# A change to a kernel

A Trainium2 kernel in raw Bass. Each change is traced through the code before it is run; then its result is given, and at the end why.

## The inputs

From the reference program:

~~~python
kernel_name = 'mk_audio_tower_d2_tok_audfeat768_r4_44afe1'
~~~

The reference program's inputs, by name, type and shape:

~~~text
x: float32 [64, 64, 192]
L0_tok_Wq: float32 [8, 16]
L0_tok_bq: float32 [8]
L0_tok_Wkv: float32 [16, 16]
L0_tok_bkv: float32 [8]
L0_attn_ln_w: float32 [192]
L0_attn_ln_b: float32 [192]
L0_attn_W_in: float32 [192, 1030]
L0_attn_conv_w: float32 [640, 1, 4]
L0_attn_conv_b: float32 [640]
L0_attn_A_log: float32 [6]
L0_attn_D: float32 [6]
L0_attn_dt_bias: float32 [6]
L0_attn_norm_w: float32 [384]
L0_attn_W_out: float32 [384, 192]
L0_ffn_w_fc: float32 [192, 6144]
L0_ffn_w_proj: float32 [6144, 192]
L0_ffn_w_gate: float32 [192, 8]
L1_attn_W_qkv: float32 [192, 576]
L1_attn_b_qkv: float32 [576]
L1_ffn_Wg: float32 [3, 192]
L1_ffn_W1: float32 [3, 192, 768]
L1_ffn_b1: float32 [3, 768]
L1_ffn_W2: float32 [3, 768, 192]
L1_ffn_b2: float32 [3, 192]
~~~

## The kernel

This version passes the check below. Parts that the changes do not touch are left out, as marked.

~~~python
from contextlib import ExitStack
from dataclasses import dataclass
from typing import Callable
import concourse.bass as bass
import math
import numpy as np
from concourse import mybir
F32 = mybir.dt.float32
BF16 = mybir.dt.bfloat16
F16 = mybir.dt.float16
F32R = mybir.dt.float32r
I32 = mybir.dt.int32
# ... lines 13 to 16 left out
P = 128
BLK = 32
D = 192
HD = 96
LEFT = D - 128
N_TOK = 2048
TILES = N_TOK // P
FR, FR2 = 16, 8
NH, HP = 6, 64
DI = NH * HP
# ... lines 27 to 30 left out
SB = 512
HID = 768
HC = HID // P
E1, E2 = 8, 3
# ... lines 35 to 38 left out
QKV = 3 * D + 1 + 2 * E2
# ... lines 40 to 43 left out
    decay = np.where(same32 & (diff >= 0), np.float32(0.99) ** np.maximum(diff, 0).astype(np.float32), 0) / np.sqrt(np.float32(D))
# ... lines 45 to 80 left out
        self.k, self.odd, self.i = k, odd, k * 2 + odd
def pipelined(eng, n, stages, depth, straight=False, steps=2):
    first = depth + 1
    first += (n - first) % steps
    def step(t, turn=0):
        for lag, stage in stages:
            i = t - lag
            if 0 <= i and (i < n or not isinstance(turn, int)):
                stage(Tile(turn * (steps // 2) + i // 2, i % 2))
    if straight or first >= n:
        for t in range(n + depth - 1):
            step(t)
        return
    for t in range(first):
        step(t)
    with eng.Fori(0, (n - first) // steps) as turn:
        for t in range(first, first + steps):
            step(t, turn)
    for t in range(n, n + depth - 1):
        step(t)
# ... lines 101 to 103 left out
def need_alone(eng, m, *counts):
    counts = [(sem, value if isinstance(value, int) else eng.snap(value)) for sem, value in counts]
    if not all(isinstance(value, int) for _, value in counts):
# ... lines 107 to 112 stand in the diff
def build(nc, dram):
    with ExitStack() as ctx:
        def sb(name, shape, dt=F32):
            return ctx.enter_context(nc.sbuf_tensor(name, shape, dt))
        m = Memory(nc, ctx, sb)
        ps = ctx.enter_context(nc.psum_tensor("psum", [P, 8, 512], F32))
        banks = [ps[:, n, :] for n in range(8)]
# ... lines 120 to 129 left out
        with ExitStack() as late:
            w = ExpertMemory(nc, late)
            with ExitStack() as first:
                w.hold_first(nc, first)
# ... lines 134 to 148 stand in the diff
        @block.sync
        def _(sp):
            run.sync(sp)
        @block.gpsimd
        def _(pool):
# ... lines 154 to 156 left out
        def _(pe):
# ... lines 158 to 160 left out
        def _(act):
# ... lines 162 to 164 left out
        def _(dve):
            routed.vector(dve)
            run.vector(dve)
class Memory:
    def __init__(self, nc, ctx, sb):
        table, at = constant_table()
        places, width = param_places()
# ... lines 172 to 185 left out
        self.w_qkv = sb("w_qkv", [HD + 1, 2, QKV])
# ... lines 187 to 197 left out
        self.score_slot = sb("score_by_slot", [P, T2])
        self.out_row = sb("out_row", [P, T2], U32)
# ... lines 200 to 204 left out
        self.w_qkv_loaded = ctx.enter_context(nc.semaphore("w_qkv_loaded"))
        self.qkv_zeroed = ctx.enter_context(nc.semaphore("qkv_zeroed"))
        self.wg_loaded = ctx.enter_context(nc.semaphore("wg_loaded"))
class Placed:
    def __init__(self, nc, at):
        self.nc, self.at = nc, at
    def __call__(self, name, shape, dt=F32):
        t = self.nc.alloc_sbuf_tensor_at(name, shape, dt, offset=self.at)
        self.at += -(-4 * math.prod(shape[1:]) // 32) * 32
        return t
STACK_LOADS = 4
E1_EARLY = 5
LOAD_AT = (4, 12, 20)
def load_stacked(sp, to, rows, n_exp, loaded):
    to = to.rearrange("p (e c h) -> p e c h", e=n_exp, c=2)
    rows = rows.rearrange("p (e c h) -> p e c h", e=n_exp, c=2)
    over = P - HD
    sp.dma_start(to[0:HD, :, 0, :], rows[:, :, 0, :]).then_inc(loaded, 16)
    sp.dma_start(to[HD:P, :, 0, :], rows[0:over, :, 1, :]).then_inc(loaded, 16)
    for top in (0, LEFT):
        sp.dma_start(to[top:top + LEFT, :, 1, :], rows[over:HD, :, 1, :]).then_inc(loaded, 16)
# ... lines 226 to 241 stand in the diff
        self.w1_high = place("w1_high", [P, E2 * 2 * HID], F32R)
        self.w2 = place("w2", [P, E2 * HC * D])
        self.b2 = place("b2", [P, E2 * D])
        self.b1 = place("b1_rows", [HD, per_part])
        self.b1_high = place("b1_high", [HD, per_part])
        self.b1_low = place("b1_low", [HD, per_part])
class SsmMemory:
    def __init__(self, nc, ctx):
        def sb(name, shape):
            return ctx.enter_context(nc.sbuf_tensor(name, shape, F32))
# ... lines 252 to 254 left out
    def hold_inputs(self, m):
        self.arena = m.w_fc_high
        split = 4 * N_TOK
        self.ut_parts = self.arena[0:HD + 1, 0:split].rearrange("p (w h n) -> p w h n", w=2, h=2)
        self.w_parts = self.arena[0:HD + 1, split:].rearrange("p (w h n) -> p w h n", w=2, h=2)
    def semaphore(self, name):
        self.semaphores.append(self.nc.alloc_semaphore(name))
        return self.semaphores[-1]
def merge_frames(nc, dram, m, s, banks):
    with ExitStack() as ctx:
        def sb(name, shape, dt=F32):
            return ctx.enter_context(nc.sbuf_tensor(name, shape, dt))
        def sem(name):
            return s.semaphore(name)
# ... lines 269 to 335 left out
                nc.tensor.transpose(ps_wv, wv_sel[:, :], c["ident"]).then_inc(wv_mm, 1)
# ... lines 337 to 357 left out
                    nc.tensor.transpose(ps_pt, pn[:, t.odd, :], c["ident"]).then_inc(pt_mm, 1)
# ... lines 359 to 389 left out
                        last = nc.tensor.transpose(ps_u[:, ch, :], u[:, t.odd, ch * HD:(ch + 1) * HD], c["ident"])
# ... lines 391 to 541 left out
def project_in(nc, dram, m, s, banks):
    with ExitStack() as ctx:
        def sb(name, shape, dt=F32):
            return ctx.enter_context(nc.sbuf_tensor(name, shape, dt))
        def sem(name):
            return s.semaphore(name)
# ... lines 548 to 555 left out
        proj, gate_out, tap3, taps, conv_silu = (sem(n) for n in ("projected", "gate_ready", "last_tap_done", "taps_done", "conv_ready"))
# ... lines 557 to 559 left out
        with nc.Block() as block:
            @block.tensor
            def _(pe):
                def superblock(j):
                    for kind, c, ch in chunks:
# ... lines 565 to 569 left out
                        for half, w, u in terms:
                            k = HD + 1 if half == 0 and u == 0 else HD
                            last = nc.tensor.matmul(bank_of[kind][c][:, :], s.w_parts[0:k, w, half, ch * P:(ch + 1) * P], s.ut_parts[0:k, u, half, bass.ds(j * SB, SB)],
                                                    start=(half, w, u) == terms[0], stop=(half, w, u) == terms[-1])
                        last.then_inc(proj, 1)
# ... lines 575 to 580 stand in the diff
                act.wait_ge(mag_done, 1)
                act.activation(ex[:, :], mag[:, :], ACT.Exp, scale=-1.0).then_inc(exp_done, 1)
                act.wait_ge(one_done, 1)
# ... lines 584 to 592 left out
                def silu(j, c):
                    act.wait_ge(taps, 3 * (5 * j + c + 1))
# ... lines 595 to 616 left out
            def _(dve):
# ... lines 618 to 647 left out
def state_space(nc, dram, m, s, ps):
    with ExitStack() as ctx:
        def sb(name, shape, dt=F32):
            return ctx.enter_context(nc.sbuf_tensor(name, shape, dt))
        def sem(name):
            return s.semaphore(name)
# ... lines 654 to 658 left out
        place = Placed(nc, m.parts_at + 4 * E1_EARLY * 2 * HID)
        mix = place("mix", [P, 2, NH, 4, BLK])
        xt = place("x_dt", [P, 2, DI])
# ... lines 662 to 691 left out
        with nc.Block() as block:
            @block.sync
            def _(sp):
# ... lines 695 to 697 left out
                def store(t):
                    sp.wait_ge(xf_done, t.i + 1)
                    sp.dma_start(dram["x1"][bass.ds(t.i * P, P), :], xf[:, t.odd, :]).then_inc(row_sent[t.odd], 16)
                pipelined(sp, TILES, [(8, store), (0, copy_tile)], 12)
                for sent in row_sent:
# ... lines 703 to 708 stand in the diff
                    pe.wait_ge(upto_done, t.i + 1)
                    need(pe, exp_done, t.i)
                    nc.tensor.matmul(ps_d, c["after"], a_upto[:, t.odd, :, :].rearrange("p h t -> p (h t)"), start=True, stop=True).then_inc(d_mm, 1)
# ... lines 712 to 716 left out
                        last = nc.tensor.transpose(ps_x[:, ch * P:(ch + 1) * P], xb[:, t.odd, ch, :], c["ident"])
# ... lines 718 to 735 left out
                    nc.tensor.matmul(ps_q[t.odd], sqs[:, t.odd, 1, :], c["ones"][:, 0:1], start=True, stop=True).then_inc(q_mm, 1)
                def turn(t):
# ... lines 738 to 740 left out
                        last = nc.tensor.transpose(ps_u[:, ch, :], xf[:, t.odd, ch * HD:(ch + 1) * HD], c["ident"])
# ... lines 742 to 769 left out
                def high_weights(t):
                    e = t.i - 6
                    if 0 <= e < E1_EARLY:
                        of_one = slice(e * 2 * HID, (e + 1) * 2 * HID)
                        act.activation(m.w_fc_high[:, of_one], m.w_fc[:, of_one], ACT.Identity).then_inc(m.w_fc_high_ready, 1)
# ... lines 775 to 876 left out
def pair_dispatch(nc, m, banks, w, ctx, room):
    def sb(name, shape, dt=F32):
        return ctx.enter_context(nc.sbuf_tensor(f"{name}_pairs", shape, dt))
    def sem(name):
        return ctx.enter_context(nc.semaphore(f"{name}_pairs"))
    c = m.c
    cols = 2 * TILES
    last = cols - 1
# ... lines 885 to 887 left out
    part = sb("tiles_part", [P, E1])
# ... lines 889 to 891 left out
    place = sb("places", [P, E1, cols])
# ... lines 893 to 901 left out
    zeroed, turned, one_hot_set, step, counted, gate_exp, in_tile_set, token_in_tile_set, row_set, in_row_set, far_squared, far_set, tokens_mm, tokens_set, experts_set = (sem(n) for n in (
        "zeroed", "narrow_constants", "one_hot_set", "step", "counted", "gate_exp", "in_tile_set", "token_in_tile_set", "row_set", "in_row_set", "squared", "last_rows_set",
        "tokens_product", "tokens_set", "experts_set"))
# ... lines 905 to 915 stand in the diff
                pe.wait_ge(far_set, 1)
            elif a % chunk == 0:
# ... lines 918 to 929 stand in the diff
                squared = act.activation(in_row[:, a, :], c["iota"], ACT.Square, bias=at[:, 2, a:a + 1])
            squared.then_inc(far_squared, 1)
# ... lines 932 to 942 stand in the diff
            done[0] += 1
            ins.then_inc(step, 1)
            dve.wait_ge(step, done[0])
        nc.vector.tensor_tensor(one_hot[:, :, :], m.pick[:, :].unsqueeze(1).to_broadcast([P, E1, cols]),
# ... lines 947 to 950 left out
        dve.wait_ge(zeroed, 2)
        nc.vector.tensor_tensor(own[:, :], run[:, 1:, last], run[:, 0:E1, last], ALU.subtract).then_inc(one_hot_set, 1)
# ... lines 953 to 987 left out
        nc.vector.tensor_scalar(m.expert1[:, :], expert_f[:, :], float(E1 - 1), None, ALU.min).then_inc(experts_set, 1)
        dve.wait_ge(gate_exp, 1)
        then(nc.vector.tensor_scalar(m.gate[:, :, 0], m.gate[:, :, 1], 1.0, None, ALU.add))
# ... lines 991 to 997 stand in the diff
        return ctx.enter_context(nc.semaphore(f"{name}_sequences"))
    c = m.c
    NS, UNITS = N_TOK // BLK, P // BLK
    col = sb("columns", [NS, 8])
    high, low_pick, slot, tile_part, tile, group, total, score = (col[:, n:n + 1] for n in range(8))
# ... lines 1003 to 1007 left out
    part = sb("tiles_part", [NS, 3, E2])
# ... lines 1009 to 1013 left out
    averaged, below, exp_done, zeroed, step, one_hot_set, counted, spread_set, spread_mm, tokens_set, experts_set, rows_set = (sem(n) for n in (
        "averaged", "below_best", "exp_ready", "zeroed", "step", "one_hot_set", "counted", "spread_set", "spread_product", "tokens_set", "experts_set", "rows_set"))
    ps_z, ps_before, ps_total = banks[0][0:NS, 0:E2], banks[1][0:NS, 0:E2], banks[2][0:NS, 0:E2]
    ps_row = banks[3][:, 0:3 * T2].rearrange("p (w t) -> p w t", w=3)
    def tensor(pe):
        of_seq = m.logits2[:, :].rearrange("p (s e) -> p s e", e=E2)
        for e in range(E2):
            last = nc.tensor.matmul(ps_z[:, e:e + 1], of_seq[:, :, e], c["ones"][:, 0:1], start=True, stop=True)
        last.then_inc(averaged, 1)
        pe.wait_ge(one_hot_set, 1)
        nc.tensor.matmul(ps_total, m.ones16[0:NS, 0:NS], one_hot[:, :], start=True, stop=True).then_inc(counted, 1)
# ... lines 1025 to 1030 stand in the diff
    def gpsimd(pool):
        nc.gpsimd.memset(tiles[:, 0:1], 0.0).then_inc(zeroed, 1)
    def vector(dve):
        done = [0]
        def then(ins):
            done[0] += 1
            ins.then_inc(step, 1)
            dve.wait_ge(step, done[0])
        dve.wait_ge(averaged, 1)
        then(nc.vector.reduce_max(high, ps_z, AX_X))
        nc.vector.tensor_scalar(less[:, 0, :], ps_z, high, None, ALU.subtract).then_inc(below, 1)
# ... lines 1042 to 1060 left out
        nc.vector.tensor_scalar(in_tile[:, 2, :], c["iota"][0:NS, 0:T2], tile, score, ALU.is_equal, ALU.mult).then_inc(spread_set, 1)
# ... lines 1062 to 1067 left out
        nc.vector.tensor_tensor(m.out_row[:, :], row_f[:, 1, :], row_f[:, 0, :], ALU.add)
        nc.vector.tensor_copy(m.score_slot[:, :], ps_row[:, 2, :]).then_inc(rows_set, 1)
        then(nc.vector.tensor_tensor(ended[:, :, :], c["iota"][0:NS, 0:T2].unsqueeze(2).to_broadcast([NS, T2, E2]),
# ... lines 1071 to 1078 stand in the diff
    terms = [(REST, HIGH, 0, P), (FIRST, LOW, 0, P), (ONES, LOW, 1, LEFT + 2) if biased else (STACK, LOW, 1, P), (FIRST, HIGH, 0, P), (STACK, HIGH, 1, P)]
    pieces = [(512, HID - 512), (0, 512)]
    at_once = 4
    def sb(name, shape, dt=F32):
        return ctx.enter_context(nc.sbuf_tensor(f"{name}_{tag}", shape, dt))
    def sem(name):
        return ctx.enter_context(nc.semaphore(f"{name}_{tag}"))
    c = m.c
    x = sb("rows_in", [P, 2, D + LEFT])
    xt = sb("rows_turned", [P, 2, 4, P], F32R)
# ... lines 1089 to 1091 left out
    warm = sb("gelu_warm", [P, 1])
# ... lines 1093 to 1095 left out
    if merge:
        h_rows, score_slot, out_row = merge
# ... lines 1098 to 1104 left out
    ps_t = [ps[:, 3, :], ps[:, 4, 0:256]]
# ... lines 1106 to 1125 left out
    def gpsimd(pool):
        def gather(t):
            need(pool, x_mm, t.i - 1)
            nc.gpsimd.indirect_dma_start(out=x[:, t.odd, 0:D], out_offset=None, in_=src,
                                         in_offset=bass.IndirectOffsetOnAxis(ap=tile_token[:, t.i:t.i + 1], axis=0)).then_inc(x_in[t.odd], 16)
            if merge:
                nc.gpsimd.indirect_dma_start(out=h[:, t.i, :], out_offset=None, in_=h_rows,
                                             in_offset=bass.IndirectOffsetOnAxis(ap=tile_token[:, t.i:t.i + 1], axis=0)).then_inc(x_in[t.odd], 16)
        def scatter(t):
            if t.i == 0:
                pool.wait_ge(routed.rows_set, 1)
# ... lines 1137 to 1139 left out
        pool.wait_ge(routed.tokens_set, 1)
        pipelined(pool, n_tiles, [(0, gather)] + ([(4, scatter)] if merge else []), 5 if merge else 1, straight=True)
    def tensor(pe):
# ... lines 1143 to 1148 stand in the diff
            need(pe, x_low, 2 * t.i)
            nc.tensor.transpose(ps_x[:, 0, :], x[:, t.odd, 0:P], c["ident"])
            nc.tensor.transpose(ps_x[:, 1, :], x[:, t.odd, P:2 * P], c["ident"]).then_inc(x_mm, 1)
        taken = {}
        def take_experts(first):
            some = range(first, min(first + at_once, n_tiles))
            _, values = nc.values_load_multi_w_load_instructions(tile_expert[0:1, some.start:some.stop], (mybir.EngineType.PE,), min_val=0, max_val=n_exp - 1,
                                                                   skip_runtime_bounds_check_because="the dispatch keeps it between 0 and the last expert")
# ... lines 1157 to 1165 stand in the diff
            for at, width in pieces:
                for x_part, w_part, block_of, k in terms:
                    last = nc.tensor.matmul(ps_h[t.odd][:, at:at + width], xt[0:k, t.odd, x_part, :],
                                            w_up[w_part][0:k, bass.ds((e * 2 + block_of) * HID + at, width)],
# ... lines 1170 to 1175 left out
                last = nc.tensor.transpose(ps_t[ch // 4][:, (ch % 4) * P:(ch % 4 + 1) * P], hid[:, t.odd, ch * P:(ch + 1) * P], c["ident"])
# ... lines 1177 to 1189 left out
        pipelined(pe, n_tiles, [(4, down), (3, turn_hidden), (2, up), (1, turn_rows)], 5, straight=True)
# ... lines 1191 to 1202 left out
        pipelined(act, n_tiles, [(2, activate), (1, take_rows)], 5, steps=4)
    def vector(dve):
        def low_weights(e):
            dve.wait_ge(m.w_fc_high_ready, e + 1)
            nc.vector.tensor_tensor(split.of_expert(m.w_fc_low, e), split.of_expert(m.w_fc, e), split.of_expert(m.w_fc_high, e), ALU.subtract).then_inc(split.low_ready, 1)
# ... lines 1208 to 1251 left out
def linear_attention(nc, dram, m, weights, ps):
    with ExitStack() as ctx:
        def sb(name, shape, dt=F32):
            return ctx.enter_context(nc.sbuf_tensor(name, shape, dt))
        def sem(name):
            return ctx.enter_context(nc.semaphore(name))
        c = m.c
        R, AHEAD, A_TO_B = D + 1, 4, 5
# ... lines 1260 to 1265 left out
        xn = sb("xn", [P, 2, D])
        xt = sb("rows_turned3", [HD + 1, 2, 2, P])
# ... lines 1268 to 1296 stand in the diff
            "folded_query_product", "value_product", "folded_query_out", "value_out", "gate_columns_out", "score2_product", "weights_ready", "attended2", "h4_ready",
            "sums_b", "mean_var_b", "shift_b", "xn_b_ready", "logits2_out"))
        def row(i):
            return m.h[:, i, 0:D]
        def of_expert(t, e):
            return t[:, e * 2 * HID:(e + 1) * 2 * HID]
        def slots(t):
            return slice(0 if t.i < TILES else 1, 2 if t.i >= A_TO_B else 1)
        with nc.Block() as block:
            @block.sync
            def _(sp):
                def store(t):
                    sp.wait_ge(xn_b, t.i + 1)
                    sp.dma_start(dram["x2"][t.i * P:(t.i + 1) * P, :], xn[:, t.odd, :]).then_inc(row_sent[t.odd], 16)
                def store_h(t):
                    sp.wait_ge(h4, t.i + 1)
                    sp.dma_start(dram["h4"][t.i * P:(t.i + 1) * P, :], row(t.i)).then_inc(h_sent, 16)
                over = HD // E2
                for e in range(E2):
                    bias = dram["w1"][HD:HD + 1, e * 2 * HID:e * 2 * HID + HID].rearrange("a (q j) -> (a q) j", q=over)
                    sp.dma_start(weights.b1[e * over:(e + 1) * over, :], bias).then_inc(b1_loaded, 16)
                def place_bias(t):
# ... lines 1319 to 1325 stand in the diff
                                             values[e * over:(e + 1) * over, :]).then_inc(b1_placed, 16)
                def load_next(t):
# ... lines 1328 to 1331 left out
                    if e < E2:
                        of_one = slice(e * HC * D, (e + 1) * HC * D)
                        sp.dma_start(weights.w2[:, of_one], dram["w2"][:, of_one]).then_inc(weights.w2_loaded, 16)
                    else:
                        sp.dma_start(weights.b2[:, :], dram["b2"].to_broadcast([P, E2 * D])).then_inc(weights.w2_loaded, 16)
# ... lines 1337 to 1342 left out
            def _(pool):
# ... lines 1344 to 1349 left out
                def roots(t):
# ... lines 1351 to 1353 left out
                    need(pool, h4, t.i - 7)
                    need(pool, xn_b, t.i - A_TO_B - 7)
                    need(pool, l_out, t.i - A_TO_B - 7)
                    nc.gpsimd.tensor_tensor(rstd[:, t.i % 8, at], ve[:, t.odd, at], c["minus_half"].to_broadcast([P, at.stop - at.start]), ALU.pow).then_inc(roots_done, 1)
# ... lines 1358 to 1382 stand in the diff
                def add_second(t):
                    dve.wait_ge(first_added, t.i + 1)
                    nc.vector.scalar_tensor_tensor(row(t.i), y[:, t.i % AHEAD, 1, :], m.gate[:, t.i, 1:2], row(t.i), ALU.mult, ALU.add).then_inc(h3, 1)
                def sum_a(t):
                    dve.wait_ge(h3, t.i + 1)
                    nc.vector.bn_stats(st[:, t.odd, 0, :], row(t.i)).then_inc(sums_a, 1)
                def moments_a(t):
# ... lines 1390 to 1392 left out
                def decay(t):
                    dve.wait_ge(s_mm, t.i + 1)
                    need(dve, o_mm, t.i - 1)
                    nc.vector.scalar_tensor_tensor(w[:, t.odd, :], ps_s, rstd[:, t.i % 8, 0:1], c["decay"], ALU.mult, ALU.mult).then_inc(w_out, 1)
                def residual(t):
                    dve.wait_ge(o_mm, t.i + 1)
                    dve.wait_ge(tail_out, t.i + 1)
                    nc.vector.scalar_tensor_tensor(m.h[:, t.i, 0:R + E2], ps_o, rstd[:, t.i % 8, 0:1], m.h[:, t.i, 0:R + E2], ALU.mult, ALU.add).then_inc(h4, 1)
                def sum_b(t):
                    dve.wait_ge(h4, t.i + 1)
                    nc.vector.bn_stats(st[:, t.odd, 1, :], row(t.i)).then_inc(sums_b, 1)
                def moments_b(t):
# ... lines 1405 to 1407 left out
                def set_shift(t):
                    dve.wait_ge(roots_done, t.i + A_TO_B + 1)
                    need(dve, xn_b, t.i - 1)
                    nc.vector.tensor_scalar(shift[:, t.odd:t.odd + 1], mv[:, 1 - t.odd, 1, 0:1], rstd[:, (t.i + A_TO_B) % 8, 1:2], -1.0, ALU.mult, ALU.mult).then_inc(shift_set, 1)
                def set_logits(t):
                    groups = P // BLK
# ... lines 1414 to 1424 stand in the diff
                        act.wait_ge(mv_a, t.i + 1)
                    if t.i >= A_TO_B:
                        act.wait_ge(mv_b, t.i - A_TO_B + 1)
                    need(act, roots_done, t.i - 1)
                    need(act, std_set, min(t.i - 1, TILES))
                    act.activation(ve[:, t.odd, at], mv[:, t.odd, at, 1], ACT.Identity, bias=c["eps"]).then_inc(eps_done, 1)
                def deviation(t):
                    if t.i < TILES:
                        act.wait_ge(roots_done, t.i + 1)
                        act.activation(m.h[:, t.i, D:D + 1], ve[:, t.odd, 0:1], ACT.Identity, scale=rstd[:, t.i % 8, 0:1]).then_inc(std_set, 1)
                def take_turned(t):
                    if t.i < TILES:
                        act.wait_ge(t_mm, t.i + 1)
                        need(act, s_mm, t.i - 1)
                        act.activation(xt[:, t.odd, :, :], ps_t, ACT.Identity).then_inc(t_out, 1)
                def take_products(t):
                    if t.i < TILES:
                        act.wait_ge(z_mm, t.i + 1)
                        act.activation(z[:, t.odd, :, :], ps_z[t.odd], ACT.Identity).then_inc(z_out, 1)
                        act.wait_ge(v_mm, t.i + 1)
                        need(act, o_mm, t.i - 1)
                        act.activation(v[:, t.odd, :], ps_v[t.odd][:, 0:R + E2], ACT.Identity, scale=rstd[:, t.i % 8, 0:1]).then_inc(v_out, 1)
                        act.activation(m.h[:, t.i, R:R + E2], ps_v[t.odd][:, R + E2:], ACT.Identity).then_inc(tail_out, 1)
                def norm_b(t):
                    if t.i >= A_TO_B:
                        i, odd = t.i - A_TO_B, 1 - t.odd
# ... lines 1451 to 1496 stand in the diff
                    for ch, cols in enumerate(chunk_cols):
# ... lines 1498 to 1511 stand in the diff
                        last = nc.tensor.matmul(ps_v[t.odd], xt[0:k, t.odd, ch, :], m.w_qkv[0:k, ch, 2 * D:], start=ch == 0, stop=ch == 1)
                    last.then_inc(v_mm, 1)
                def score(t):
# ... lines 1515 to 1519 left out
                def attend(t):
                    pe.wait_ge(w_out, t.i + 1)
# ... lines 1522 to 1528 stand in the diff
        return np.concatenate([a, np.zeros((P - a.shape[0], n), a.dtype)]) if a.shape[0] < P else a
    wkv = v["L0_tok_Wkv"]
    rows = {
# ... lines 1532 to 1559 left out
def kernel(**inputs):
# ... lines 1561 to 1564 left out
    dram = {n: nc.dram_tensor("in_" + n, a.shape, F32, kind="ExternalInput").ap() for n, a in arrays.items()}
    for n, shape in {**OUTPUTS, **DEBUG}.items():
        dram[n] = nc.dram_tensor(n, shape, F32, kind="ExternalOutput").ap()
    for n, shape in SCRATCH.items():
        dram[n] = nc.dram_tensor(n, shape, F32, kind="Internal").ap()
# ... lines 1570 to 1572 left out
~~~

## The check

Each version is built for the chip and then run in the instruction-level simulator with its race detector on. The run must end, and the outputs must be finite and agree with the reference within bounds. A version can fail by a data race, a semaphore race, a deadlock, NaN or inf, wrong values, a read of memory that it has not written, or a refusal by the build. The simulator fills memory that was never written with NaN and refuses most reads of bytes that still belong to an earlier tile. The race detector takes semaphore waits and drains, with what follows from them, as order. Queue order serves between TensorE's matmuls and transposes, except in the row-tile case below; on another engine it does not order a compute instruction's write after an earlier compute instruction's read, whatever the distance. It also counts as data races, when nothing orders them, two engines on one PSUM bank and 32-partition quadrant, reads included; two matmuls from different row tiles of one tiling mode into one bank and quadrant; and two Pool instructions in which different Q7 cores both read or both write the same 16 partitions, the cores being counted from each operand's start partition. A wait on an engine's compute instruction covers its earlier compute instructions. Most reads of SBUF or PSUM bytes last written under another tensor's name are refused, padding included.

## Change 1, to the kernel above

~~~diff
--- before.py
+++ after.py
@@ -107,6 +107,9 @@
         eng.wait_ge(m.loaded, 16)
     for sem, value in counts:
         need(eng, sem, value)
+def stay_busy(nc, m, to, count):
+    for _ in range(count):
+        nc.tensor.transpose(to, m.c["ident"], m.c["ident"])
 def after_first(eng, sem, turn, value):
     if not (isinstance(turn, int) and turn == 0):
         eng.wait_ge(sem, value)
@@ -134,15 +137,15 @@
                 room = first.enter_context(nc.sbuf_tensor("hidden_room_1", [P, 4 * HID], F32))
                 routed = pair_dispatch(nc, m, banks, w, first, room)
                 run = experts(nc, m, ps, 1, E1, T1, first, room, m.expert1, m.token1, routed, dram["x1"], dram["y1"], [m.w_fc_high, m.w_fc_low], w.w_proj, None,
-                              ACT.Gelu_apprx_tanh, (w.w_proj_loaded, 16), split=w, dram=dram)
+                              ACT.Gelu_apprx_tanh, (w.w_proj_loaded, 16), split=w, dram=dram, parts_ready=(w.low_ready, E1))
                 dispatch_and_run(nc, routed, run)
             w.hold_second(nc, late, m)
             linear_attention(nc, dram, m, w, ps)
             with ExitStack() as second:
                 room = second.enter_context(nc.sbuf_tensor("hidden_room_2", [P, 4 * HID], F32))
-                routed = sequence_dispatch(nc, m, banks, second)
+                routed = sequence_dispatch(nc, m, banks, w, second)
                 run = experts(nc, m, ps, 2, E2, T2, second, room, m.expert2, m.token2, routed, dram["x2"], dram["out"], [w.w1_high, w.w1_low], w.w2, w.b2,
-                              ACT.Gelu, (w.w2_loaded, 16 * (E2 + 1)), merge=(dram["h4"], m.score_slot, m.out_row))
+                              ACT.Gelu, (w.w2_loaded, 16 * (E2 + 1)), merge=(dram["h4"], m.score_slot, m.out_row), parts_ready=(w.w1_low_ready, 2 * E2))
                 dispatch_and_run(nc, routed, run)
 def dispatch_and_run(nc, routed, run):
     with nc.Block() as block:
@@ -226,16 +229,22 @@
 class ExpertMemory:
     def __init__(self, nc, ctx):
         self.w_proj = ctx.enter_context(nc.sbuf_tensor("w_proj", [P, E1 * HC * D], F32))
+        self.w1_at = -(-nc.sbuf_base // 32) * 32
         self.w1_low = ctx.enter_context(nc.sbuf_tensor("w1_low", [P, E2 * 2 * HID], F32R))
         self.w1 = self.w1_low[:, :].bitcast(F32)
         self.w_proj_loaded = ctx.enter_context(nc.semaphore("w_proj_loaded"))
         self.w1_loaded = ctx.enter_context(nc.semaphore("w1_loaded"))
         self.w2_loaded = ctx.enter_context(nc.semaphore("w2_loaded"))
+        self.w1_high_ready = ctx.enter_context(nc.semaphore("w1_high_ready"))
+        self.w1_low_ready = ctx.enter_context(nc.semaphore("w1_low_ready"))
     @staticmethod
     def of_expert(t, e):
         return t[:, e * 2 * HID:(e + 1) * 2 * HID]
     def hold_first(self, nc, ctx):
         self.low_ready = ctx.enter_context(nc.semaphore("w_fc_low_ready"))
+        place = Placed(nc, self.w1_at)
+        self.w_t = place("w_qkv_turned", [HD, 3, 2, D + 1])
+        self.centre = place("centring", [HD + 1, 2, D + 1])
     def hold_second(self, nc, ctx, m):
         place = Placed(nc, m.parts_at)
         per_part = E2 * HID // HD
@@ -575,6 +584,8 @@
                 superblock(0)
                 with pe.Fori(1, N_TOK // SB) as j:
                     superblock(j)
+                pe.wait_ge(taps, 3 * (5 * (N_TOK // SB - 1) + 1))
+                stay_busy(nc, m, banks[0][:, 0:P], 56)
             @block.scalar
             def _(act):
                 act.activation(e_a[:, :], p["A_log"], ACT.Exp).then_inc(ea_done, 1)
@@ -703,6 +714,7 @@
                     sp.wait_ge(sent, 16 * TILES // 2)
             @block.tensor
             def _(pe):
+                stay_busy(nc, m, ps[:, 7, 0:P], 8)
                 pe.wait_ge(wo_ready, 3)
                 pe.wait_ge(m.w_gate_loaded, 16)
                 def decay_and_bc(t):
@@ -905,11 +917,51 @@
     flat = "p e a -> p (e a)"
     ps_before, ps_total, ps_token = banks[0][:, 0:E1], banks[1][:, 0:E1], banks[2][:, 0:T1]
     chunk = 8
+    R = D + 1
+    chunk_rows, chunk_cols = (HD, R - HD), (slice(0, R - HD), slice(HD, R))
+    centre_set, diagonal_set, centre_ready, turned_mm, turned_out, values_mm, values_out, folded_mm, folded_out, gated_mm, gated_out = (sem(n) for n in (
+        "centring_set", "centring_diagonal_set", "centring_ready", "w_qkv_turned_mm", "w_qkv_turned_out", "values_centred_mm", "values_centred", "folded_mm", "folded", "value_gate_mm", "value_gate"))
+    two = "p (c n) -> p c n"
+    ps_wt = [banks[b][0:HD, 0:2 * R].rearrange(two, c=2) for b in (3, 4, 5)]
+    ps_cv = banks[6][0:HD + 1, 0:2 * (QKV - 2 * D)].rearrange(two, c=2)
+    ps_fold = banks[7][0:HD + 1, 0:2 * R].rearrange(two, c=2)
+    ps_vg = banks[3][0:HD + 1, 0:2 * E2].rearrange(two, c=2)
+    def centre_and_turn(pe, n):
+        for ch in range(2):
+            d = slice(n * D + ch * HD, n * D + (ch + 1) * HD)
+            for part, k in enumerate(chunk_rows):
+                last = nc.tensor.matmul(ps_wt[n][:, ch, :], m.w_qkv[0:k, part, d], w.centre[0:k, part, :], start=part == 0, stop=part == 1)
+        last.then_inc(turned_mm, 1)
+    def centre_values(pe):
+        for part, cols_of in enumerate(chunk_cols):
+            for ch, k in enumerate(chunk_rows):
+                last = nc.tensor.matmul(ps_cv[:, part, :], w.centre[0:k, ch, cols_of], m.w_qkv[0:k, ch, 2 * D:], start=ch == 0, stop=ch == 1)
+        last.then_inc(values_mm, 1)
+    def fold(pe):
+        pe.wait_ge(turned_out, 2)
+        for part, cols_of in enumerate(chunk_cols):
+            for ch in range(2):
+                last = nc.tensor.matmul(ps_fold[:, part, :], w.w_t[:, 0, ch, cols_of], w.w_t[:, 1, ch, :], start=ch == 0, stop=ch == 1)
+        last.then_inc(folded_mm, 1)
+        pe.wait_ge(turned_out, 3)
+        pe.wait_ge(values_out, 1)
+        for part, cols_of in enumerate(chunk_cols):
+            for ch in range(2):
+                last = nc.tensor.matmul(ps_vg[:, part, :], w.w_t[:, 2, ch, cols_of], m.w_qkv[0:HD, ch, 3 * D + 1 + E2:], start=ch == 0, stop=ch == 1)
+        last.then_inc(gated_mm, 1)
     def tensor(pe):
+        pe.wait_ge(centre_ready, 1)
+        pe.wait_ge(m.w_qkv_loaded, 16 * 6)
+        pe.wait_ge(m.wg_loaded, 16)
+        pe.wait_ge(m.qkv_zeroed, 2)
+        centre_and_turn(pe, 0)
+        centre_and_turn(pe, 1)
         pe.wait_ge(turned, 2)
         pe.wait_ge(one_hot_set, 1)
         nc.tensor.matmul(ps_total, m.ones16[:, :], own[:, :], start=True, stop=True).then_inc(counted, 1)
         nc.tensor.matmul(ps_before, m.before16[:, :], own[:, :], start=True, stop=True).then_inc(counted, 1)
+        centre_and_turn(pe, 2)
+        centre_values(pe)
         pe.wait_ge(token_in_tile_set, 1)
         for a in range(cols):
             if a == cols - chunk:
@@ -918,12 +970,18 @@
                 pe.wait_ge(in_row_set, a // chunk + 1)
             done = nc.tensor.matmul(ps_token, in_row[:, a, :], token_in_tile[:, a, :], start=a == 0, stop=a == cols - 1)
         done.then_inc(tokens_mm, 1)
+        fold(pe)
+        pe.wait_ge(folded_out, 1)
+        pe.wait_ge(gated_out, 1)
     def scalar(act):
         act.activation(m.ones16[:, :], c["ones"], ACT.Identity).then_inc(turned, 1)
         act.activation(m.before16[:, :], c["before"], ACT.Identity).then_inc(turned, 1)
         act.activation(minus_iota[:, :], c["iota"], ACT.Identity, scale=-1.0).then_inc(turned, 1)
         act.wait_ge(step, 1)
         act.activation(m.gate[:, :, 1], m.gate[:, :, 1], ACT.Exp).then_inc(gate_exp, 1)
+        for n in range(2):
+            act.wait_ge(turned_mm, n + 1)
+            act.activation(w.w_t[:, n, :, :], ps_wt[n], ACT.Identity).then_inc(turned_out, 1)
         def mark_last_rows():
             act.wait_ge(row_set, 1)
             for a in range(cols - chunk, cols):
@@ -932,11 +990,29 @@
             act.wait_ge(far_squared, 1)
             act.activation(in_row[:, cols - chunk:, :], in_row[:, cols - chunk:, :], ACT.Relu, bias=1.0, scale=-1.0).then_inc(far_set, 1)
         mark_last_rows()
+        act.wait_ge(turned_mm, 3)
+        act.activation(w.w_t[:, 2, :, :], ps_wt[2], ACT.Identity).then_inc(turned_out, 1)
+        act.wait_ge(values_mm, 1)
+        act.activation(m.w_qkv[:, :, 2 * D:], ps_cv, ACT.Identity).then_inc(values_out, 1)
         for e in range(E1_EARLY, E1):
             act.activation(w.of_expert(m.w_fc_high, e), w.of_expert(m.w_fc, e), ACT.Identity).then_inc(m.w_fc_high_ready, 1)
+        act.wait_ge(folded_mm, 1)
+        act.activation(m.w_qkv[:, :, 0:R], ps_fold, ACT.Identity).then_inc(folded_out, 1)
+        act.wait_ge(gated_mm, 1)
+        act.activation(m.w_qkv[:, :, 3 * D + 1:3 * D + 1 + E2], ps_vg, ACT.Identity).then_inc(gated_out, 1)
     def gpsimd(pool):
         nc.gpsimd.memset(run[:, 0, last:], 0.0).then_inc(zeroed, 1)
         nc.gpsimd.memset(tiles[:, 0:1], 0.0).then_inc(zeroed, 1)
+        nc.gpsimd.memset(w.centre[:, :, 0:D], -1.0 / D).then_inc(centre_set, 1)
+        nc.gpsimd.memset(w.centre[:, :, D:R], 0.0).then_inc(centre_set, 1)
+        pool.wait_ge(zeroed, 2)
+        pool.wait_ge(centre_set, 2)
+        nc.gpsimd.memset(w.centre[HD:HD + 1, :, :], 0.0).then_inc(diagonal_set, 1)
+        for ch in range(2):
+            nc.gpsimd.tensor_scalar(w.centre[0:HD, ch, ch * HD:(ch + 1) * HD], c["ident"][0:HD, 0:HD], 1.0 / D, None, ALU.subtract).then_inc(diagonal_set, 1)
+        pool.wait_ge(diagonal_set, 3)
+        nc.gpsimd.memset(w.centre[HD:HD + 1, 1, D:R], 1.0).then_inc(centre_ready, 1)
+        pool.wait_ge(centre_ready, 1)
     def vector(dve):
         done = [0]
         def then(ins):
@@ -991,7 +1067,7 @@
         then(nc.vector.reciprocal(m.gate[:, :, 0], m.gate[:, :, 0]))
         then(nc.vector.tensor_tensor(m.gate[:, :, 1], m.gate[:, :, 1], m.gate[:, :, 0], ALU.mult))
     return Stage(tensor, scalar, gpsimd, vector, tokens_set=tokens_set, experts_set=experts_set)
-def sequence_dispatch(nc, m, banks, ctx):
+def sequence_dispatch(nc, m, banks, w, ctx):
     def sb(name, shape, dt=F32):
         return ctx.enter_context(nc.sbuf_tensor(f"{name}_sequences", shape, dt))
     def sem(name):
@@ -1025,6 +1101,7 @@
         nc.tensor.matmul(ps_before, m.before16[0:NS, 0:NS], one_hot[:, :], start=True, stop=True).then_inc(counted, 1)
         pe.wait_ge(spread_set, 4)
         nc.tensor.matmul(banks[3][:, 0:3 * T2], in_group[:, :], in_tile[:, :, :].rearrange("p w t -> p (w t)"), start=True, stop=True).then_inc(spread_mm, 1)
+        stay_busy(nc, m, banks[4][:, 0:P], 7)
     def scalar(act):
         act.wait_ge(below, 1)
         act.activation(less[:, 1, :], less[:, 0, :], ACT.Exp, accum_out=total).then_inc(exp_done, 1)
@@ -1071,8 +1148,12 @@
                                      ends[:, 1:].unsqueeze(1).to_broadcast([NS, T2, E2]), ALU.is_ge))
         then(nc.vector.reduce_sum(expert_f[:, :], ended[:, :, :], AX_X))
         nc.vector.tensor_scalar(m.expert2[0:NS, :], expert_f[:, :], float(E2 - 1), None, ALU.min).then_inc(experts_set, 1)
+        for e in range(E2):
+            low_part, high_part, whole = (w.of_expert(t, e).rearrange("p (c h) -> p c h", c=2) for t in (w.w1_low, w.w1_high, w.w1))
+            for block, k in ((0, P), (1, LEFT)):
+                nc.vector.tensor_tensor(low_part[0:k, block, :], whole[0:k, block, :], high_part[0:k, block, :], ALU.subtract).then_inc(w.w1_low_ready, 1)
     return Stage(tensor, scalar, gpsimd, vector, tokens_set=tokens_set, experts_set=experts_set, rows_set=rows_set)
-def experts(nc, m, ps, tag, n_exp, n_tiles, ctx, room, tile_expert, tile_token, routed, src, dst, w_up, w_down, b_down, gelu, down_loaded, merge=None, split=None, dram=None):
+def experts(nc, m, ps, tag, n_exp, n_tiles, ctx, room, tile_expert, tile_token, routed, src, dst, w_up, w_down, b_down, gelu, down_loaded, merge=None, split=None, dram=None, parts_ready=None):
     HIGH, LOW = 0, 1
     FIRST, STACK, REST, ONES = 0, 1, 2, 3
     biased = b_down is not None
@@ -1143,6 +1224,8 @@
         if biased:
             pe.wait_ge(ones_set, 2)
         pe.wait_ge(routed.experts_set, 1)
+        if merge:
+            stay_busy(nc, m, ps_t[0][:, 0:P], 13)
         def turn_rows(t):
             pe.wait_ge(x_twice, t.i + 1)
             need(pe, x_out, x_outs * t.i)
@@ -1157,9 +1240,14 @@
             taken.update(zip(some, values))
         take_experts(0)
         def up(t):
-            if split and isinstance(t.i, int) and t.i == 0:
-                pe.wait_ge(split.low_ready, n_exp)
+            if t.i == 0:
+                for done in (n_exp // 2, n_exp * 3 // 4) if split else ():
+                    pe.wait_ge(split.low_ready, done)
+                    stay_busy(nc, m, ps_t[0][:, 0:P], 14)
+                pe.wait_ge(*parts_ready)
             e = taken[t.i]
+            if merge and isinstance(t.i, int) and t.i == 0:
+                stay_busy(nc, m, ps_t[0][:, 0:P], 5)
             pe.wait_ge(x_out, x_outs * (t.i + 1))
             pe.wait_ge(x_low, 2 * (t.i + 1))
             need(pe, act_done, t.i - 1)
@@ -1268,29 +1356,16 @@
         z = sb("folded_queries", [HD + 1, 2, 2, P])
         v = sb("v_rows", [P, 2, R + E2])
         w = sb("weights_t", [P, 2, P])
-        w_t = sb("w_qkv_turned", [HD, 3, 2, R])
-        fold = sb("w_qk_folded", [HD + 1, 2, R])
-        warm = sb("exp_warm", [P, 1])
-        n_half = QKV // 2 + 1
-        halves = (slice(0, n_half), slice(n_half, QKV))
         chunk_rows = (HD, HD + 1)
         chunk_cols = (slice(0, HD + 1), slice(HD, R))
         ps_t = ps[0:HD + 1, 0, 0:2 * P].rearrange("p (c t) -> p c t", c=2)
         ps_z = [ps[0:HD + 1, b, 0:2 * P].rearrange("p (c t) -> p c t", c=2) for b in (1, 5)]
         ps_v = [ps[:, b, 0:R + 2 * E2] for b in (2, 6)]
         ps_s, ps_o = ps[:, 3, 0:P], ps[:, 4, 0:R + E2]
-        ps_mean = [ps[0:HD, b, 0:n_half] for b in (1, 2)]
-        ps_wt = [ps[0:HD, b, 0:2 * R].rearrange("p (c n) -> p c n", c=2) for b in (5, 6, 7)]
-        ps_fold = ps[0:HD + 1, 3, 0:2 * R].rearrange("p (c n) -> p c n", c=2)
-        ps_vg = ps[0:HD + 1, 4, 0:2 * E2].rearrange("p (c e) -> p c e", c=2)
         y_in = [sem(f"expert_rows_{n}") for n in range(AHEAD)]
-        w1_high_ready, w1_low_ready, b1_loaded, b1_high_ready, h_sent = sem("w1_high_ready"), sem("w1_low_ready"), sem("b1_loaded"), sem("b1_high_ready"), sem("h4_sent")
-        b1_placed = sem("b1_placed")
-        b1_low_ready = sem("b1_low_ready")
+        b1_loaded, b1_high_ready, b1_low_ready, b1_placed, h_sent = (sem(n) for n in ("b1_loaded", "b1_high_ready", "b1_low_ready", "b1_placed", "h4_sent"))
         bias_rows = weights.w1_low[LEFT:LEFT + 2, :].rearrange("p (e c h) -> p e c h", e=E2, c=2)
         row_sent = [sem("xn_b_sent_even"), sem("xn_b_sent_odd")]
-        mean_mm, centred, wt_mm, wt_out, fold_mm, fold_out, vg_out = (sem(n) for n in (
-            "column_mean_product", "weights_centred", "w_qkv_turned_mm", "w_qkv_turned_out", "fold_product", "fold_out", "value_gate_out"))
         (first_added, h3, sums_a, mv_a, eps_done, roots_done, std_set, t_mm, t_out, z_mm, v_mm, z_out, v_out, tail_out, s_mm, w_out, o_mm, h4,
          sums_b, mv_b, shift_set, xn_b, l_out) = (sem(n) for n in (
             "first_expert_added", "h3_ready", "sums_a", "mean_var_a", "var_eps_ab", "roots_ab", "deviation_set", "rows_turned3_mm", "rows_turned3_out",
@@ -1319,7 +1394,7 @@
                     if t.i == 2:
                         sp.wait_ge(b1_high_ready, 1)
                         sp.wait_ge(b1_low_ready, 1)
-                        sp.wait_ge(w1_low_ready, E2)
+                        sp.wait_ge(weights.w1_high_ready, E2)
                         for e in range(E2):
                             for at, values in ((0, weights.b1_high), (1, weights.b1_low)):
                                 sp.dma_start(bias_rows[at:at + 1, e, 1, :].rearrange("p (q j) -> p q j", q=over).bitcast(F32),
@@ -1358,25 +1433,10 @@
                 pipelined(pool, TILES + A_TO_B, [(0, gather), (3, roots)], 4, straight=True)
             @block.vector
             def _(dve):
-                dve.wait_ge(m.wg_loaded, 16)
-                for n, half in enumerate(halves):
-                    dve.wait_ge(mean_mm, n + 1)
-                    width = half.stop - half.start
-                    nc.vector.scalar_tensor_tensor(m.w_qkv[0:HD, :, half], ps_mean[n][:, 0:width].unsqueeze(1).to_broadcast([HD, 2, width]), -1.0 / D,
-                                                   m.w_qkv[0:HD, :, half], ALU.mult, ALU.add).then_inc(centred, 1)
-                def take_value_gate(t):
+                def low_bias(t):
                     if t.i == 0:
-                        dve.wait_ge(fold_mm, 2)
-                        for ch, k in enumerate(chunk_rows):
-                            nc.vector.tensor_copy(m.w_qkv[0:k, ch, 3 * D + 1:3 * D + 1 + E2], ps_vg[0:k, ch, :]).then_inc(vg_out, 1)
-                def low_weights(t):
-                    e = t.i
-                    if e == E2:
                         dve.wait_ge(b1_high_ready, 1)
                         nc.vector.tensor_tensor(weights.b1_low[:, :].bitcast(F32R), weights.b1[:, :], weights.b1_high[:, :], ALU.subtract).then_inc(b1_low_ready, 1)
-                    if e < E2:
-                        dve.wait_ge(w1_high_ready, e + 1)
-                        nc.vector.tensor_tensor(of_expert(weights.w1_low, e), of_expert(weights.w1, e), of_expert(weights.w1_high, e), ALU.subtract).then_inc(w1_low_ready, 1)
                 def add_first(t):
                     dve.wait_ge(y_in[t.i % AHEAD], 32 * (t.i // AHEAD + 1))
                     nc.vector.scalar_tensor_tensor(row(t.i), y[:, t.i % AHEAD, 0, :], m.gate[:, t.i, 0:1], row(t.i), ALU.mult, ALU.add).then_inc(first_added, 1)
@@ -1414,11 +1474,10 @@
                     nc.vector.scalar_tensor_tensor(m.logits2[:, t.i * groups * E2:(t.i + 1) * groups * E2].rearrange("p (g e) -> p g e", e=E2),
                                                    m.h[:, t.i, R:R + E2].unsqueeze(1).to_broadcast([P, groups, E2]), rstd[:, (t.i + A_TO_B) % 8, 1:2],
                                                    c["group_mean"].unsqueeze(2).to_broadcast([P, groups, E2]), ALU.mult, ALU.mult).then_inc(l_out, 1)
-                pipelined(dve, TILES, [(8, set_shift), (8, set_logits), (2, add_first), (6, decay), (2, add_second), (7, residual), (2, sum_a), (7, sum_b), (2, moments_a),
-                                       (7, moments_b), (2, take_value_gate), (4, low_weights)], 10, straight=True)
+                pipelined(dve, TILES, [(9, set_shift), (9, set_logits), (2, add_first), (6, decay), (2, add_second), (7, residual), (2, sum_a), (7, sum_b), (2, moments_a),
+                                       (7, moments_b), (3, low_bias)], 10, straight=True)
             @block.scalar
             def _(act):
-                act.activation(warm[:, :], c["ones"][:, 0:1], ACT.Exp)
                 def with_eps(t):
                     at = slots(t)
                     if t.i < TILES:
@@ -1451,46 +1510,15 @@
                         act.wait_ge(shift_set, i + 1)
                         need(act, row_sent[odd], 16 * (i // 2))
                         act.activation(xn[:, odd, :], row(i), ACT.Identity, bias=shift[:, odd:odd + 1], scale=rstd[:, t.i % 8, 1:2]).then_inc(xn_b, 1)
-                def high_weights(t):
-                    if t.i == 0:
-                        act.wait_ge(weights.w1_loaded, 16 * STACK_LOADS * E2)
-                    if t.i < E2:
-                        act.activation(of_expert(weights.w1_high, t.i), of_expert(weights.w1, t.i), ACT.Identity).then_inc(w1_high_ready, 1)
-                    if t.i == E2:
-                        act.wait_ge(b1_loaded, 16 * E2)
-                        act.activation(weights.b1_high[:, :].bitcast(F32R), weights.b1[:, :], ACT.Identity).then_inc(b1_high_ready, 1)
-                for n in range(3):
-                    act.wait_ge(wt_mm, n + 1)
-                    act.activation(w_t[:, n, :, :], ps_wt[n], ACT.Identity).then_inc(wt_out, 1)
-                act.wait_ge(fold_mm, 1)
-                act.activation(fold[:, :, :], ps_fold, ACT.Identity).then_inc(fold_out, 1)
-                pipelined(act, TILES + A_TO_B, [(3, with_eps), (4, take_turned), (5, take_products), (3, deviation), (4, norm_b), (3, high_weights)], 5, straight=True)
+                act.wait_ge(b1_loaded, 16 * E2)
+                act.activation(weights.b1_high[:, :].bitcast(F32R), weights.b1[:, :], ACT.Identity).then_inc(b1_high_ready, 1)
+                act.wait_ge(weights.w1_loaded, 16 * STACK_LOADS * E2)
+                for e in range(E2):
+                    act.activation(of_expert(weights.w1_high, e), of_expert(weights.w1, e), ACT.Identity).then_inc(weights.w1_high_ready, 1)
+                pipelined(act, TILES + A_TO_B, [(5, take_products), (3, with_eps), (4, take_turned), (4, norm_b), (3, deviation)], 6, straight=True)
             @block.tensor
             def _(pe):
-                pe.wait_ge(m.w_qkv_loaded, 16 * 6)
-                pe.wait_ge(m.wg_loaded, 16)
-                pe.wait_ge(m.qkv_zeroed, 2)
-                for n, half in enumerate(halves):
-                    for ch in range(2):
-                        last = nc.tensor.matmul(ps_mean[n][:, 0:half.stop - half.start], c["ones"][0:HD, 0:HD], m.w_qkv[0:HD, ch, half], start=ch == 0, stop=ch == 1)
-                    last.then_inc(mean_mm, 1)
-                pe.wait_ge(centred, 2)
-                for n in range(3):
-                    for ch in range(2):
-                        d = slice(n * D + ch * HD, n * D + (ch + 1) * HD)
-                        nc.tensor.transpose(ps_wt[n][:, ch, 0:HD], m.w_qkv[0:HD, 0, d], c["ident"][0:HD, 0:HD])
-                        last = nc.tensor.transpose(ps_wt[n][:, ch, HD:R], m.w_qkv[0:HD + 1, 1, d], c["ident"][0:HD + 1, 0:HD + 1])
-                    last.then_inc(wt_mm, 1)
-                pe.wait_ge(wt_out, 2)
-                for part in range(2):
-                    for ch in range(2):
-                        last = nc.tensor.matmul(ps_fold[:, part, :], w_t[:, 0, ch, chunk_cols[part]], w_t[:, 1, ch, :], start=ch == 0, stop=ch == 1)
-                last.then_inc(fold_mm, 1)
-                pe.wait_ge(wt_out, 3)
-                for part in range(2):
-                    for ch in range(2):
-                        last = nc.tensor.matmul(ps_vg[:, part, :], w_t[:, 2, ch, chunk_cols[part]], m.w_qkv[0:HD, ch, 3 * D + 1 + E2:], start=ch == 0, stop=ch == 1)
-                last.then_inc(fold_mm, 1)
+                stay_busy(nc, m, ps[:, 7, 0:P], 28)
                 def turn(t):
                     pe.wait_ge(std_set, t.i + 1)
                     need(pe, t_out, t.i)
@@ -1498,14 +1526,11 @@
                         last = nc.tensor.transpose(ps_t[:, ch, :], m.h[:, t.i, cols], c["ident"])
                     last.then_inc(t_mm, 1)
                 def project(t):
-                    if t.i == 0:
-                        pe.wait_ge(fold_out, 1)
-                        pe.wait_ge(vg_out, 2)
                     pe.wait_ge(t_out, t.i + 1)
                     need(pe, z_out, t.i - 1)
                     for part in range(2):
                         for ch, k in enumerate(chunk_rows):
-                            last = nc.tensor.matmul(ps_z[t.odd][:, part, :], fold[0:k, ch, chunk_cols[part]], xt[0:k, t.odd, ch, :], start=ch == 0, stop=ch == 1)
+                            last = nc.tensor.matmul(ps_z[t.odd][:, part, :], m.w_qkv[0:k, ch, chunk_cols[part]], xt[0:k, t.odd, ch, :], start=ch == 0, stop=ch == 1)
                     last.then_inc(z_mm, 1)
                     need(pe, tail_out, t.i - 1)
                     for ch, k in enumerate(chunk_rows):
@@ -1522,7 +1547,7 @@
                     pe.wait_ge(v_out, t.i + 1)
                     need(pe, h4, t.i)
                     nc.tensor.matmul(ps_o, w[:, t.odd, :], v[:, t.odd, :], start=True, stop=True).then_inc(o_mm, 1)
-                pipelined(pe, TILES, [(4, turn), (7, attend), (6, score), (5, project)], 8, straight=True)
+                pipelined(pe, TILES, [(5, project), (6, score), (7, attend), (4, turn)], 8, straight=True)
 def host_layout(v):
     def chunks(a, n):
         a = np.asarray(a).reshape(n, -1).T
~~~

### Trace

1. Hunks in order.
- `stay_busy`: fp32 identity transposes into a PSUM slice, no semaphore.
- `build`: passes `parts_ready`; `sequence_dispatch` takes `w`.
- `ExpertMemory`: `w1_at`; semaphores `w1_high_ready`, `w1_low_ready`; `w_t` and `centre` placed at `w1_low`'s address.
- `project_in`: waits on `taps`, 56 transposes into bank 0.
- `state_space`: 8 transposes into bank 7.
- `pair_dispatch`: centring, turning and folding of `w_qkv` move here. Banks 3 to 7, eleven semaphores, writes to `w_qkv[:, :, 0:R]`, `[2*D:]`, `[3*D+1:...]`.
- `sequence_dispatch`: 7 transposes into bank 4; `w1_low` is computed here in blocks (0, P) and (1, LEFT).
- `experts`: transposes into `ps_t[0]` (bank 3); wait on `parts_ready`.
- `linear_attention`: fold code removed; `place_bias` waits on `w1_high_ready`; stages reordered; high parts run before the ScalarE loop; 28 transposes into bank 7; `project` reads `m.w_qkv`.

2. Shapes. R = 193, QKV = 583. `ps_wt` and `ps_fold` take 386 columns, `ps_cv` takes 2·199 = 398, all under 512. `chunk_rows` is (96, 97). `chunk_cols` is 0:97 and 96:193, 97 wide each, matching the 97 partitions of `ps_cv`, `ps_fold`, `ps_vg`. `w_t` and `centre` take 4632→4640 and 1544→1568 bytes inside the 18432 of `w1_low`. The memsets on partition 96 start on a quadrant edge. No GpSimd operand is in PSUM. All of it fits.

3. Names. `centre` is fully written by the two memsets, and `w_t[:, n]` by ScalarE, before TensorE reads them. Are the bytes read later as `w1_low` under the old names? `load_stacked` writes block 0 on 0:128 and block 1 on 0:64 and 64:128, the whole of `w1`, which is a view of `w1_low`. Where it is called for `w1` is left out; `STACK_LOADS * E2` is awaited in `linear_attention`. The check closes provided that load is issued after the last use of `w_t` and `centre`.

4. Pool ordering. Both broad memsets are awaited by `centre_set, 2`. Row 96 and the diagonals on 0:96 are disjoint partitions, but cores count from the start partition, so core 0 serves both partition 96 and partitions 0 to 15. Different cores writing the same 16 partitions would need overlap in partitions; there is none. The two diagonals start at 0 and use the same cores. `diagonal_set, 3` equals three increments. `zeroed, 2` separates them from the older memsets.

5. PSUM in the merged first block. Each TensorE stream is `routed.tensor` then `run.tensor`. Bank 3: ScalarE reads `ps_wt[0]` (`turned_out` 1); `ps_vg` is written after `turned_out, 3`. `fold` is followed by `folded_out, 1` and `gated_out, 1`, ScalarE's last dispatch instructions, so all of its reads of banks 3 to 7 precede every expert matmul, the new transposes into bank 3 included. VectorE's dispatch uses banks 0 to 2 in the printed lines, so it stays off these banks.

6. `w_qkv` write after read. ScalarE writes `[2*D:]` after `values_mm, 1`; `centre_values` is TensorE's last reader of it so far, and the Trainium skill, "PSUM — Partial Sum Buffer", states that matmuls start and complete in program order, so `centre_and_turn(2)` is covered. The write to `0:R` follows `folded_mm`. `ps_vg` reads columns 580:583 after `values_out, 1`. The write to 577:580 follows `gated_mm, 1`, which lies behind `values_out`. Each pair has its wait.

7. Deadlock in that block? ScalarE waits `step, 1`, then `turned_mm` 1 and 2, which need only `centre_ready`, `qkv_zeroed` and loads. `turned_mm, 3` follows `one_hot_set`; `far_set` is given before that wait, so the token loop proceeds. `fold` needs `turned_out` 3 and `values_out`, both available by then. `folded_out` sits behind the high-weight activations, which have no printed wait. VectorE's `low_weights` needs those only. No cycle forms.

8. Values. For row r of chunk 0, `centre` holds δ − 1/D on 0:96 and −1/D elsewhere below D; row 96 is zero except a 1 at chunk 1, column D. So `ps_wt[n]` = WᵀC, the centred and turned weight with the bias at column 192. `ps_cv` part 0 gives rows 0 to 96 and part 1 rows 96 to 192, bias at its row 96; `project` reads chunk 0 with k = 96 only, so the extra row is unused. `ps_fold` matches the removed code. Column 576 and the gate columns get centred as before; the bias row passes unchanged. The arithmetic is equivalent.

9. `w1` parts. `place_bias` overwrites partitions 64:66 of block 1 in `w1_low` after `w1_high_ready, E2`, that is after ScalarE read all of `w1`. The later subtraction covers block 1 on 0:64 only, leaving the bias rows, and the biased term `(ONES, LOW, 1, LEFT + 2)` reads 0:66. Partitions 66:128 are not read as low. The six increments equal `2 * E2`. It runs in a later block than the high parts. The split case waits 4, 6, then 8 of `low_ready`; the old count was 8.

10. Second block, banks. Bank 4 is free during dispatch by the printed lines. Bank 3 holds `ps_row`, columns 0:3·T2, read by VectorE up to `tensor_copy(m.score_slot, ps_row[:, 2, :]).then_inc(rows_set, 1)`. Do the 13 transposes into `ps_t[0][:, 0:P]` collide? They follow `pe.wait_ge(routed.experts_set, 1)`, incremented by a VectorE instruction printed after that copy, and a wait covers the engine's earlier instructions. The reads are finished first. All these transposes precede `turn_hidden(0)` in queue order.

11. `project_in`. The wait is 3·(15+1) = 48, the count `silu(3, 0)` uses, so taps of superblock 3, c = 0 are complete. That clears bank 0 if it is `bank_of` for that chunk alone; the mapping is left out. Bank 7 in `state_space` is written before any TensorE product there, so readers of products come later; its layout is left out too. In `linear_attention` banks 0 to 6 are in use and bank 7 is free.

12. Reordered pipelines. ScalarE depth 6, n = 21: t runs to 25, `take_products` at lag 5 reaches i = 20. VectorE depth 10: t to 24, lag 9 reaches 15. TensorE step t: project(t−5), score(t−6), attend(t−7), turn(t−4).
- `ps_v` reuse: project(i) needs `tail_out` i−1, covering tile i−2.
- turn(i) needs `std_set` i+1 from deviation(i), last in ScalarE step i+3, and `t_out` i from the same step.
- ScalarE step t opens with take_products(t−5), needing project(t−5), which needs take_turned(t−5) from step t−1, and `o_mm` t−6, attend(t−7) of TensorE step t. That needs decay(t−7), VectorE step t−1, and `h4` t−7, residual(t−8), also step t−1.
- VectorE step t−1 opens with set_shift(t−10), needing roots(t−5), given after with_eps(t−5) in ScalarE step t−2, and `xn_b` t−11.
- norm_b in ScalarE step t is tile t−9, needing set_shift(t−9) at the head of VectorE step t, which needs roots(t−4) from step t−1.
- with_eps(t−3) needs moments_a(t−3) and moments_b(t−8), both VectorE step t−1.
Every dependency points backwards.

13. Does the lag of 9 lose `mv`? set_shift(i) at step i+9 reads `mv[:, 1-odd, 1, 0]`. moments_b(i+2) rewrites that slot later in step i+9. Set_shift(i) comes first in the step, but queue order does not order a write after a read. Before the change the read was at step i+8. The waits of `moments_b` are left out. Later VectorE self-waits close it: add_second(i+7) waits on `first_added`, incremented by add_first(i+7), issued after set_shift(i), for i+7 ≤ 15. For later tiles moments_b follows sum_b's wait on `h4` from residual(i+2), also issued after set_shift(i). The read is covered.

14. Removed waits `fold_out`, `vg_out`, loads: TensorE itself awaited `folded_out` and `gated_out` earlier, so `project` reads finished weights.

15. Weighing. No printed line shows a fault. The riskiest new access is the write into bank 3 beside `ps_row`, closed by `pe.wait_ge(routed.experts_set, 1)`; the unseen layouts of step 11 leave some risk of a race. The version is expected to pass.

Verdict before the run: it passes the check (chance of passing: 66 in 100).

### Result

The version passed the check. It also gave the right result on a Trainium2 chip.

## Why change 1 passed

A near version failed with a data race:

~~~text
PsumBankConflict: PSUM bank conflict (core 0): Activation READ(psum) and the earlier PE WRITE(psum) both use PSUM bank 7, partitions 0-31, and nothing orders them: the earlier instruction is PE instruction #961 and engine Activation is only synchronized with PE instructions through #957.
Prior Instruction I-4237 :  PE Matmult out=[dt.float32@psum_set+3973:[[4096, 97], [1, 3]]] in=[dt.float32@w_qkv_set+1163:[[1166, 96], [1, 3]], dt.float32@w_qkv_turned_3897_set+1061:[[1158, 96], [1, 97]]] start_tensor_calc=False stop_tensor_calc=True tile_size=(128, 128) tile_position=(0, 0)  update:S[value_gate_mm_pairs]++1
[cut]
~~~

From that version to this one:

~~~diff
--- before.py
+++ after.py
@@ -926,5 +926,5 @@
     ps_cv = banks[6][0:HD + 1, 0:2 * (QKV - 2 * D)].rearrange(two, c=2)
     ps_fold = banks[7][0:HD + 1, 0:2 * R].rearrange(two, c=2)
-    ps_vg = banks[7][0:HD + 1, 2 * R:2 * R + 2 * E2].rearrange(two, c=2)
+    ps_vg = banks[3][0:HD + 1, 0:2 * E2].rearrange(two, c=2)
     def centre_and_turn(pe, n):
         for ch in range(2):
~~~

The fragile place is PSUM bank assignment in `pair_dispatch`. The deciding rule comes from the check and the Trainium skill, "PSUM — Partial Sum Buffer": two engines may not use one bank and quadrant at once, even at disjoint columns.

In `fold`, TensorE increments `folded_mm`, then awaits only `turned_out, 3` and `values_out, 1` before the four matmuls into `ps_vg`. ScalarE reads `ps_fold` after `act.wait_ge(folded_mm, 1)`; TensorE awaits `folded_out` only after `fold` returns. That read and those matmuls are unordered.

The near version put `ps_vg` in bank 7, columns 386:392, beside `ps_fold`. Its message names PE #961, the matmul updating `value_gate_mm_pairs`, with ScalarE synchronized only through #957, four matmuls earlier, where `folded_mm` fires. The reader's line is cut off; of ScalarE's two printed reads of bank 7 in that version, the one over `ps_vg` follows `act.wait_ge(gated_mm, 1)`, which leaves the activation over `ps_fold`. The skill states that such a collision raises an error on the chip; no chip run of that version is shown.

Here `ps_vg = banks[3][0:HD + 1, 0:2 * E2]`. Bank 3's earlier ScalarE read, of `ps_wt[0]`, gave the first `turned_out`, covered by `pe.wait_ge(turned_out, 2)`. After the `ps_fold` matmuls, bank 7 gets no printed TensorE write until after `pe.wait_ge(folded_out, 1)`.

The trace in hindsight. Step 5 decided it: it cleared bank 3 for `ps_vg` and placed `folded_out` and `gated_out` before the expert matmuls. It did not note that the `ps_fold` read overlaps the `ps_vg` matmuls and is safe through separate banks; step 15 ranked another access riskiest. Steps 3, 10, 11 and 13 leaned on left-out lines: the `w1` load, VectorE's dispatch reads, `bank_of`, the bank layout of `state_space`, the waits of `moments_b`. The pass settles these for the check: no race on banks 0 and 7, no refused read of `w1_low`.

To carry over. When two matmul outputs are produced back to back and the first is read by another engine after its own semaphore, check that the second lies in another PSUM bank or quadrant, or waits for that read; disjoint columns of one bank do not separate them.
